# A change to a kernel

A Trainium2 kernel in Tile for eight cores. Each change is traced through the code before it is run; then its result is given, and at the end why.

## The inputs

From the reference program:

~~~python
kernel_name = 'mk_seq_preln_d1_jaxref_r4_b929b8'
~~~

The reference program's inputs, by name, type and shape, before any split over the cores:

~~~text
L0_attn_x: bfloat16 [4, 2048, 256]
L0_attn_W_in: bfloat16 [1024, 256]
L0_attn_conv_w: bfloat16 [512, 1, 4]
L0_attn_conv_b: bfloat16 [512]
L0_attn_W_x: bfloat16 [33, 512]
L0_attn_W_dt: bfloat16 [512, 1]
L0_attn_b_dt: bfloat16 [512]
L0_attn_A_log: bfloat16 [16]
L0_attn_D: bfloat16 [512]
L0_attn_W_out: bfloat16 [256, 512]
L0_ffn_w1_w: bfloat16 [1024, 256]
L0_ffn_w1_s: bfloat16 [1024]
L0_ffn_w2_w: bfloat16 [1024, 256]
L0_ffn_w2_s: bfloat16 [1024]
L0_ffn_h1_w: bfloat16 [1024, 1024]
L0_ffn_h1_s: bfloat16 [1024]
L0_ffn_h2_w: bfloat16 [1024, 1024]
L0_ffn_h2_s: bfloat16 [1024]
L0_ffn_w3_w: bfloat16 [256, 1024]
L0_ffn_w3_s: bfloat16 [256]
~~~

## The kernel

This version passes the check below.

~~~python
import concourse.bass as bass
import concourse.tile as tile
from concourse import mybir
from concourse.masks import make_identity
BF = mybir.dt.bfloat16
F32 = mybir.dt.float32
ALU = mybir.AluOpType
ACTF = mybir.ActivationFunctionType
ENG = mybir.EngineType
CORES = [list(range(8))]
CHUNKS = (256, 512, 512, 512, 256)
TM = max(CHUNKS)
STARTS = tuple(sum(CHUNKS[:i]) for i in range(len(CHUNKS)))
def input_shard_spec():
    eight = ("core_a", "core_b", "hbm")
    return {
        "L0_ffn_w1_w": (eight, None),
        "L0_ffn_w1_s": (eight,),
        "L0_ffn_w2_w": (eight, None),
        "L0_ffn_w2_s": (eight,),
        "L0_ffn_h1_w": (eight, None),
        "L0_ffn_h1_s": (eight,),
        "L0_ffn_h2_w": (eight, None),
        "L0_ffn_h2_s": (eight,),
        "L0_ffn_w3_w": (eight, None),
        "L0_ffn_w3_s": (eight,),
        "L0_attn_W_out": (eight, None),
        "L0_attn_W_dt": ("hbm", None),
        "L0_attn_b_dt": ("hbm",),
        "L0_attn_D": ("hbm",),
    }
def kernel(tc, ins, outs):
    nc = tc.nc
    out = outs[0]
    x = ins["L0_attn_x"]
    pid = nc.partition_id()
    half = pid % 2
    batch = pid // 2
    with (
        tc.sbuf_pool(name="const", bufs=1) as cp,
        tc.sbuf_pool(name="work", bufs=2) as wp,
        tc.sbuf_pool(name="scan", bufs=2) as sp,
        tc.psum_pool(name="pmisc", bufs=5) as pm,
        tc.psum_pool(name="py", bufs=1) as py,
        tc.tile_pool(name="dram", bufs=2, space=bass.MemoryType.DRAM) as dp,
    ):
        ident = cp.tile([128, 128], BF, name="ident")
        mhalf = cp.tile([128, 4], F32, name="mhalf")
        wn = cp.tile([128, 6, 256], BF, name="wn")
        wx = cp.tile([33, 4, 128], BF, name="wx")
        cw = cp.tile([128, 4, 4], BF, name="cw")
        cb = cp.tile([128, 4], BF, name="cb")
        wdt = cp.tile([33, 256], BF, name="wdt")
        bdt = cp.tile([128, 2], BF, name="bdt")
        alog = cp.tile([128, 16], BF, name="alog")
        dsk = cp.tile([128, 2], BF, name="dsk")
        aneg = cp.tile([128, 16], F32, name="aneg")
        winT = cp.tile([128, 2, 6, 128], BF, name="winT")
        wxT = cp.tile([128, 4, 33], BF, name="wxT")
        cwf = cp.tile([128, 4, 4], F32, name="cwf")
        cbf = cp.tile([128, 4], F32, name="cbf")
        bdtf = cp.tile([128, 2], F32, name="bdtf")
        dskf = cp.tile([128, 2], F32, name="dskf")
        cdiag = cp.tile([128, 4, 4, 128], BF, name="cdiag")
        ddiag = cp.tile([128, 2, 128], BF, name="ddiag")
        state = cp.tile([128, 32, 2], F32, name="state")
        warm = cp.tile([128, 1], F32, name="warm")
        halo = cp.tile([128, 4, 4], BF, name="halo")
        xts = {}
        own = half * 256
        oth = 256 - half * 256
        def load_x(c):
            T, t0 = CHUNKS[c], STARTS[c]
            xt = wp.tile([128, TM // 128, 256], BF, name="xt", tag="xt")
            nc.sync.dma_start(
                out=xt[:, : T // 128, :],
                in_=x[bass.ds(batch, 1), t0 : t0 + T, :].rearrange("o (j p) d -> p (o j) d", p=128),
            )
            xts[c] = xt
        WSPEC = (
            ("w1", 128, 256, "yall"),
            ("w2", 128, 256, "yc"),
            ("W_out", 32, 512, "yy"),
            ("h1", 128, 1024, "hh0"),
            ("h2", 128, 1024, "g1"),
            ("w3", 32, 1024, "wnat"),
        )
        wnat = {}
        sc5 = cp.tile([128, 5], BF, name="sc5")
        scf = cp.tile([128, 5], F32, name="scf")
        def setup_loads():
            nc.vector.memset(sc5[:], 0.0)
            nc.vector.memset(wdt[:], 0.0)
            nc.vector.memset(mhalf[:], -0.5)
            nc.vector.memset(state[:], 0.0)
            nc.vector.memset(warm[:], 0.0)
            make_identity(nc, ident[:])
            load_x(0)
            w_in = ins["L0_attn_W_in"]
            for i, off in enumerate((own, oth, 512 + half * 256)):
                nc.sync.dma_start(
                    out=wn[:, 2 * i : 2 * i + 2, :],
                    in_=w_in[bass.ds(off, 256), :].rearrange("(k p) c -> p k c", p=128),
                )
            for nm, rows, cols, tag in WSPEC:
                t = wp.tile([128, 1024], BF, name="wnat", tag=tag, bufs=1)
                src = ins["L0_attn_W_out" if nm == "W_out" else f"L0_ffn_{nm}_w"]
                nc.sync.dma_start(out=t[:rows, :cols], in_=src[:, :])
                wnat[nm] = t
            nc.sync.dma_start(out=bdt[:], in_=ins["L0_attn_b_dt"][:].rearrange("(k p) -> p k", p=128))
            load_x(1)
            for i, off in enumerate((own, oth)):
                nc.gpsimd.dma_start(
                    out=cw[:, 2 * i : 2 * i + 2, :],
                    in_=ins["L0_attn_conv_w"][bass.ds(off, 256), :, :].rearrange("(k p) o t -> p k (o t)", p=128),
                )
                nc.scalar.dma_start(
                    out=wx[:, 2 * i : 2 * i + 2, :],
                    in_=ins["L0_attn_W_x"][:, bass.ds(off, 256)].rearrange("r (k p) -> r k p", p=128),
                )
            nc.scalar.activation(warm[:], warm[:], ACTF.Silu)
        def late_loads():
            for i, off in enumerate((own, oth)):
                nc.gpsimd.dma_start(
                    out=cb[:, 2 * i : 2 * i + 2],
                    in_=ins["L0_attn_conv_b"][bass.ds(off, 256)].rearrange("(k p) -> p k", p=128),
                )
            for j, (nm, rows) in enumerate((("w1", 128), ("w2", 128), ("h1", 128), ("h2", 128), ("w3", 32))):
                nc.gpsimd.dma_start(out=sc5[:rows, j : j + 1], in_=ins[f"L0_ffn_{nm}_s"][:].unsqueeze(1))
            nc.gpsimd.dma_start(out=wdt[32:33, :], in_=ins["L0_attn_W_dt"][:, :].rearrange("e o -> o e"))
            nc.gpsimd.dma_start(out=dsk[:], in_=ins["L0_attn_D"][:].rearrange("(k p) -> p k", p=128))
            nc.gpsimd.dma_start(out=alog[:], in_=ins["L0_attn_A_log"][:].unsqueeze(0).to_broadcast([128, 16]))
        def setup_weights():
            for g in range(2):
                for k in range(2):
                    pt = pm.tile([128, 3, 128], BF, name="pt", tag="m")
                    for j in range(3):
                        nc.tensor.transpose(pt[:, j, :], wn[:, 3 * g + j, 128 * k : 128 * k + 128], ident[:])
                    nc.scalar.copy(winT[:, k, 3 * g : 3 * g + 3, :], pt[:])
        def setup_wx():
            pt = pm.tile([128, 4, 64], BF, name="pt", tag="m")
            for j in range(4):
                nc.tensor.transpose(pt[:, j, :33], wx[:, j, :], ident[:33, :33])
            nc.scalar.copy(wxT[:], pt[:, :, :33])
        def setup_conv():
            nc.vector.tensor_copy(cwf[:], cw[:])
            for e in range(4):
                for k in range(4):
                    nc.vector.tensor_scalar_mul(cdiag[:, e, k, :], ident[:], cwf[:, e, k : k + 1])
            nc.vector.tensor_copy(cbf[:], cb[:])
            nc.vector.tensor_copy(bdtf[:], bdt[:])
        def setup_d():
            nc.vector.tensor_copy(dskf[:], dsk[:])
            for e in range(2):
                nc.vector.tensor_scalar_mul(ddiag[:, e, :], ident[:], dskf[:, e : e + 1])
        def setup_a():
            nc.scalar.activation(aneg[:], alog[:], ACTF.Exp)
            nc.scalar.mul(aneg[:], aneg[:], -1.0)
        NW1, NH, NW3, NWO = 256, 1024, 256, 128
        o_w1, o_w2, o_wo = 0, NW1, 2 * NW1
        o_h1 = 2 * NW1 + NWO
        o_h2 = o_h1 + NH
        o_w3 = o_h2 + NH
        NTOT = o_w3 + NW3
        wall = cp.tile([128, 8, NTOT], BF, name="wall")
        def weights():
            wmine = wp.tile([128, NTOT], BF, name="wmine", tag="oall", bufs=1)
            nc.vector.tensor_copy(scf[:], sc5[:])
            offs = {"w1": o_w1, "w2": o_w2, "W_out": o_wo, "h1": o_h1, "h2": o_h2, "w3": o_w3}
            scol = {"w1": 0, "w2": 1, "h1": 2, "h2": 3, "w3": 4}
            for nm, rows, cols, _ in WSPEC:
                t = wnat[nm]
                if nm in scol:
                    j = scol[nm]
                    nc.vector.tensor_scalar_mul(t[:rows, :cols], t[:rows, :cols], scf[:rows, j : j + 1])
                else:
                    nc.vector.tensor_scalar_mul(t[:rows, :cols], t[:rows, :cols], 0.5)
                nb = cols // 128
                pt = pm.tile([128, nb, rows], BF, name="pt", tag="m")
                for j in range(nb):
                    nc.tensor.transpose(pt[:, j, :], t[:rows, 128 * j : 128 * j + 128], ident[:rows, :rows])
                off = offs[nm]
                nc.vector.tensor_copy(wmine[:, off : off + nb * rows].rearrange("p (j r) -> p j r", r=rows), pt[:])
                yield
            with tc.collective(replica_groups=CORES, shared_outs=[wall[:]], sems=1) as cc:
                (recv,) = cc.sems
                cc.remote_dma_broadcast_einops(wall[:], wmine[:], remote_sem=recv, repeat="R p f -> S p R f")
                cc.wait_inc(recv, 16, acquire=[wall[:]])
        def ln_stats(src):
            n = len(src)
            st = wp.tile([128, 4, 6], F32, name="lnst", tag="lnst")
            mv = wp.tile([128, 4, 2], F32, name="lnmv", tag="lnmv")
            rs = wp.tile([128, 4, 1], F32, name="lnrs", tag="lnrs")
            p = src[0].shape[0]
            for j in range(n):
                nc.vector.bn_stats(st[:p, j, :], src[j])
            for j in range(n):
                nc.vector.bn_aggr(mv[:p, j, :], st[:p, j, :])
            nc.vector.tensor_scalar_add(rs[:p, :n, :], mv[:p, :n, 1:2], 1e-5)
            return mv, rs
        def ln_pow(st, src):
            rs, p, n = st[1], src[0].shape[0], len(src)
            nc.gpsimd.tensor_tensor(rs[:p, :n, :], rs[:p, :n, :], mhalf[:p, :n].unsqueeze(2), ALU.pow)
        def ln_norm(src, dst, st):
            mv, rs = st
            p = src[0].shape[0]
            for j in range(len(src)):
                nc.vector.tensor_scalar(dst[j], src[j], mv[:p, j, 0:1], rs[:p, j, :], ALU.subtract, ALU.mult)
        class A:
            def __init__(self, c):
                self.c, self.T = c, CHUNKS[c]
            def stats(self):
                n = self.T // 128
                xt = xts.pop(self.c)
                self.src = [xt[:, j, :] for j in range(n)]
                self.st = ln_stats(self.src)
            def pow(self):
                ln_pow(self.st, self.src)
            def norm(self):
                T, n = self.T, self.T // 128
                xn = wp.tile([128, TM // 128, 256], BF, name="xn", tag="xn", bufs=1)
                ln_norm(self.src, [xn[:, j, :] for j in range(n)], self.st)
                self.xnT = wp.tile([128, 2, TM], BF, name="xnT", tag="xnT")
                pt = pm.tile([128, 2, TM], BF, name="pt", tag="m")
                for j in range(n):
                    for k in range(2):
                        nc.tensor.transpose(
                            pt[:, k, 128 * j : 128 * j + 128], xn[:, j, 128 * k : 128 * k + 128], ident[:]
                        )
                nc.scalar.copy(self.xnT[:, :, :T], pt[:, :, :T])
            def inproj(self):
                T = self.T
                self.xpad = xpad = wp.tile([128, 4, TM + 4], BF, name="xpad", tag="xpad", bufs=1)
                if self.c == 0:
                    nc.vector.memset(xpad[:, :, 0:4], 0.0)
                else:
                    nc.scalar.copy(xpad[:, :, 0:4], halo[:])
                for e in range(4):
                    pp = pm.tile([128, TM], F32, name="pp", tag="m")
                    for k in range(2):
                        nc.tensor.matmul(
                            pp[:, :T], lhsT=winT[:, k, e, :], rhs=self.xnT[:, k, :T], start=k == 0, stop=k == 1
                        )
                    nc.scalar.copy(xpad[:, e, 4 : T + 4], pp[:, :T])
                nc.scalar.copy(halo[:], xpad[:, :, T : T + 4])
            def conv(self):
                T = self.T
                self.xc = wp.tile([128, 4, TM], BF, name="xc", tag="xc")
                for e in range(4):
                    pp = pm.tile([128, TM], F32, name="pp", tag="m")
                    for k in range(4):
                        nc.tensor.matmul(
                            pp[:, :T],
                            lhsT=cdiag[:, e, k, :],
                            rhs=self.xpad[:, e, k + 1 : k + 1 + T],
                            start=k == 0,
                            stop=k == 3,
                        )
                    nc.scalar.activation(self.xc[:, e, :T], pp[:, :T], ACTF.Silu, bias=cbf[:, e : e + 1])
            def ssm_(self):
                T = self.T
                ps = pm.tile([33, TM], F32, name="ps", tag="m")
                for e in range(4):
                    nc.tensor.matmul(
                        ps[:, :T], lhsT=wxT[:, e, :], rhs=self.xc[:, e, :T], start=e == 0, stop=e == 3
                    )
                self.ssm = ssm = wp.tile([33, TM], BF, name="ssm", tag="ssm")
                nc.scalar.copy(ssm[:, :T], ps[:, :T])
                self.bcd = dp.tile([32, T], BF, name="bcd", tag="bcd")
                nc.sync.dma_start(out=self.bcd[:, :], in_=ssm[0:32, :T])
                self.bb, self.cc = [], []
                self.bcast(0)
            def dt_(self):
                T, ssm = self.T, self.ssm
                self.dt = wp.tile([128, 2, TM + 2], BF, name="dt", tag="dt")
                nc.vector.memset(self.dt[:, :, 0:2], 1e30)
                for e in range(2):
                    pp = pm.tile([128, TM], F32, name="pp", tag="m")
                    nc.tensor.matmul(
                        pp[:, :T], lhsT=wdt[:, 128 * e : 128 * e + 128], rhs=ssm[:, :T], start=True, stop=True
                    )
                    nc.scalar.activation(self.dt[:, e, 2 : T + 2], pp[:, :T], ACTF.Softplus, bias=bdtf[:, e : e + 1])
            def bcast(self, q):
                T = self.T
                for lst, nm, r in ((self.bb, "bb", 4 * q), (self.cc, "cc_", 16 + 4 * q)):
                    dst = wp.tile([128, 4, TM], BF, name=nm, tag=nm, bufs=6 if nm == "bb" else 5)
                    nc.sync.dma_start(
                        out=dst[:, :, :T],
                        in_=self.bcd[r : r + 4, :].unsqueeze(0).to_broadcast([128, 4, T]),
                    )
                    lst.append(dst)
            def dtx_(self):
                T = self.T
                self.dtx = wp.tile([128, 2, TM], BF, name="dtx", tag="dtx")
                nc.vector.tensor_tensor(
                    self.dtx[:, :, :T], self.dt[:, :, 2 : T + 2], self.xc[:, 0:2, :T], ALU.mult
                )
        class S:
            def __init__(self, a):
                self.a, self.c, self.T = a, a.c, a.T
                self.av, self.hv = {}, {}
            def exps(self, i):
                T = self.T
                t = sp.tile([128, 4 * (TM + 2)], BF, name="a", tag="a", bufs=5)
                for d in range(2):
                    nc.scalar.activation(
                        t[:, 2 * d * (T + 2) : 2 * (d + 1) * (T + 2)].rearrange("p (e t) -> p e t", e=2),
                        self.a.dt[:, :, : T + 2],
                        ACTF.Exp,
                        scale=aneg[:, 2 * i + d : 2 * i + d + 1],
                    )
                self.av[i] = t
            def rows(self, i):
                return self.hv[i][:, : 4 * (self.T + 2)].rearrange("p (d e t) -> p d e t", d=2, e=2)
            def head(self, i):
                self.hv[i] = sp.tile([128, 4 * (TM + 2)], BF, name="h", tag="h", bufs=4)
                nc.gpsimd.tensor_copy(
                    self.rows(i)[:, :, :, 0:2].rearrange("p d e t -> p (d e) t"),
                    state[:, 4 * i : 4 * i + 4, :],
                )
            def yinit(self):
                T, a = self.T, self.a
                self.yp = yp = py.tile([128, 2, TM], F32, name="yp", tag="yp")
                for e in range(2):
                    for k in range(2):
                        nc.tensor.matmul(
                            yp[:, e, :T], lhsT=winT[:, k, 4 + e, :], rhs=a.xnT[:, k, :T], start=k == 0, stop=False
                        )
                    nc.tensor.matmul(yp[:, e, :T], lhsT=ddiag[:, e, :], rhs=a.xc[:, e, :T], start=False, stop=False)
            def scan(self, i, mid=None, split=False):
                T, q, r = self.T, i // 2, 2 * (i % 2)
                a, h, v = self.av.pop(i), self.hv[i], self.rows(i)
                nc.vector.tensor_tensor(
                    v[:, :, :, 2 : T + 2],
                    self.a.bb[q][:, r : r + 2, :T].unsqueeze(2).to_broadcast([128, 2, 2, T]),
                    self.a.dtx[:, :, :T].unsqueeze(1).to_broadcast([128, 2, 2, T]),
                    ALU.mult,
                )
                if mid and not split:
                    mid()
                cuts = (0, 2, 4) if split else (0, 4)
                for r0, r1 in zip(cuts, cuts[1:]):
                    w = slice(r0 * (T + 2), r1 * (T + 2))
                    nc.vector.tensor_tensor_scan(h[:, w], a[:, w], h[:, w], 0.0, ALU.mult, ALU.add)
                    if mid and split and r0 == 0:
                        mid()
            def outc(self, i, mid=None, dve=False):
                T, q, r = self.T, i // 2, 2 * (i % 2)
                v = self.rows(i)
                if STARTS[self.c] + T < 2048:
                    nc.gpsimd.tensor_copy(
                        state[:, 4 * i : 4 * i + 4, 1:2],
                        v[:, :, :, T + 1 : T + 2].rearrange("p d e t -> p (d e) t"),
                    )
                for d in range(2):
                    eng = nc.vector if dve and d else nc.gpsimd
                    eng.tensor_tensor(
                        v[:, d, :, 2 : T + 2],
                        v[:, d, :, 2 : T + 2],
                        self.a.cc[q][:, r + d, :T].unsqueeze(1).to_broadcast([128, 2, T]),
                        ALU.mult,
                    )
                    if mid and d == 0:
                        mid()
            def dsum(self, i):
                T, v = self.T, self.rows(i)
                for e in range(2):
                    for d in range(2):
                        nc.tensor.matmul(
                            self.yp[:, e, :T], lhsT=ident[:], rhs=v[:, d, e, 2 : T + 2], start=False, stop=(i == 7 and d == 1)
                        )
                self.hv.pop(i)
            def gate_act(self):
                T = self.T
                self.th = wp.tile([128, 2, TM], F32, name="th", tag="th", bufs=1)
                nc.scalar.activation(self.th[:, :, :T], self.yp[:, :, :T], ACTF.Tanh, scale=0.5)
            def gate_mul(self):
                T, ts = self.T, self.T // 8
                self.yy = wp.tile([128, 8, 2, ts], BF, name="yy", tag="yy", bufs=1)
                for e in range(2):
                    nc.vector.scalar_tensor_tensor(
                        self.yy[:, :, e, :],
                        self.th[:, e, :T].rearrange("p (s i) -> p s i", s=8),
                        1.0,
                        self.yp[:, e, :T].rearrange("p (s i) -> p s i", s=8),
                        ALU.add,
                        ALU.mult,
                    )
        class F:
            def __init__(self, s, tag="px"):
                self.c, self.T, self.yy, self.tag = s.c, s.T, s.yy, tag
                self.ts, self.nt = self.T // 8, self.T // 2
                self.nm, self.rows = max(1, self.nt // 128), min(128, self.nt)
            def send(self):
                ts, pid_ = self.ts, pid
                self.yall = wp.tile([128, 8, 2, ts], BF, name="yall", tag="yall", bufs=1)
                with tc.collective(replica_groups=CORES, shared_outs=[self.yall[:]], sems=1) as cc:
                    (recv,) = cc.sems
                    inc = cc.remote_dma_broadcast_einops(
                        self.yall[:].rearrange("p r k i -> p (r k i)"),
                        self.yy[:].rearrange("p s k i -> p (s k i)"),
                        remote_sem=recv,
                        rearrange="R p (S f) -> S p (R f)",
                    )
                    cc.wait_inc(recv, inc, acquire=[self.yall[:]])
                t0 = STARTS[self.c]
                self.xr = wp.tile([128, TM // 256, 256], BF, name="xr", tag="xr")
                for b in range(4):
                    p0, m = (b * ts) % 128, (b * ts) // 128
                    nc.sync.dma_start(out=self.xr[p0 : p0 + ts, m, :], in_=x[b, bass.ds(t0 + pid * ts, ts), :])
            def outproj(self):
                nt, rows = self.nt, self.rows
                yv = self.yall[:].rearrange("p (b h) k i -> p b h k i", h=2)
                yc = wp.tile([128, 4, 256], BF, name="yc", tag="yc", bufs=1)
                for r in range(4):
                    nc.vector.tensor_copy(
                        yc[:, r, :nt].rearrange("p (b i) -> p b i", b=4), yv[:, :, r // 2, r % 2, :]
                    )
                self.px = px = py.tile([128, TM // 256, 256], F32, name="px", tag=self.tag)
                for m in range(self.nm):
                    for r in range(4):
                        nc.tensor.matmul(
                            px[:rows, m, :],
                            lhsT=yc[:, r, 128 * m : 128 * m + rows],
                            rhs=wall[:, :, o_wo + 32 * r : o_wo + 32 * r + 32],
                            start=r == 0 and m == 0,
                            stop=False,
                            skip_group_check=True,
                        )
                    nc.tensor.matmul(
                        px[:rows, m, :],
                        lhsT=ident[:rows, :rows],
                        rhs=self.xr[:rows, m, :],
                        start=False,
                        stop=True,
                        skip_group_check=True,
                    )
            def stats(self):
                self.src = [self.px[: self.rows, m, :] for m in range(self.nm)]
                self.st = ln_stats(self.src)
            def pow(self):
                ln_pow(self.st, self.src)
            def norm(self):
                nt, rows = self.nt, self.rows
                xn = wp.tile([128, TM // 256, 256], BF, name="xn2", tag="xn2", bufs=1)
                ln_norm(self.src, [xn[:rows, m, :] for m in range(self.nm)], self.st)
                self.zT = wp.tile([128, 2, 256], BF, name="zT", tag="zT", bufs=1)
                pt = pm.tile([128, 2, 256], BF, name="ptf", tag="m")
                for m in range(self.nm):
                    for k in range(2):
                        nc.tensor.transpose(
                            pt[:, k, 128 * m : 128 * m + rows],
                            xn[:rows, m, 128 * k : 128 * k + 128],
                            ident[:rows, :rows],
                        )
                nc.scalar.copy(self.zT[:, :, :nt], pt[:, :, :nt])
            def glu(self):
                nt = self.nt
                self.sg = wp.tile([128, 8, 256], BF, name="sg", tag="hh0", bufs=1)
                self.z2 = wp.tile([128, 8, 256], BF, name="z2", tag="g1", bufs=1)
                for o in range(0, 8, 2):
                    for dst, off in ((self.sg, o_w1), (self.z2, o_w2)):
                        pz = pm.tile([128, 2, 256], F32, name="pz", tag="m")
                        for q in range(2):
                            for k in range(2):
                                nc.tensor.matmul(
                                    pz[:, q, :nt],
                                    lhsT=wall[:, o + q, off + 128 * k : off + 128 * k + 128],
                                    rhs=self.zT[:, k, :nt],
                                    start=k == 0,
                                    stop=k == 1,
                                )
                        if dst is self.sg:
                            nc.scalar.activation(dst[:, o : o + 2, :nt], pz[:, :, :nt], ACTF.Silu)
                        else:
                            nc.scalar.copy(dst[:, o : o + 2, :nt], pz[:, :, :nt])
            def gmul(self):
                v = slice(0, 8)
                nc.vector.tensor_tensor(
                    self.z2[:, v, : self.nt], self.z2[:, v, : self.nt], self.sg[:, v, : self.nt], ALU.mult
                )
                self.src_ = self.z2
            def hid(self, l):
                nt, off = self.nt, (o_h1, o_h2)[l]
                dst = wp.tile([128, 8, 256], BF, name=f"hh{l}", tag=("hh0", "g1")[l], bufs=1)
                for o2 in range(4):
                    pz = pm.tile([128, 2, 256], F32, name="pz", tag="m")
                    for q in range(2):
                        for k in range(8):
                            nc.tensor.matmul(
                                pz[:, q, :nt],
                                lhsT=wall[:, 2 * o2 + q, off + 128 * k : off + 128 * k + 128],
                                rhs=self.src_[:, k, :nt],
                                start=k == 0,
                                stop=k == 7,
                            )
                    nc.scalar.activation(dst[:, 2 * o2 : 2 * o2 + 2, :nt], pz[:, :, :nt], ACTF.Gelu)
                    yield
                self.src_ = dst
            def w3(self):
                rows, nm = self.rows, self.nm
                for m in range(nm):
                    for k in range(8):
                        nc.tensor.matmul(
                            self.px[:rows, m, :],
                            lhsT=self.src_[:, k, 128 * m : 128 * m + rows],
                            rhs=wall[:, :, o_w3 + 32 * k : o_w3 + 32 * k + 32],
                            start=False,
                            stop=k == 7,
                            skip_group_check=True,
                        )
                self.osend = wp.tile([128, nm, 256], BF, name="osend", tag="osend", bufs=1)
                nc.scalar.copy(self.osend[:rows], self.px[:rows, :nm, :])
            def finish(self):
                nm, ts, T = self.nm, self.ts, self.T
                oall = wp.tile([128, 8, nm, 256], BF, name="oall", tag="oall", bufs=1)
                with tc.collective(replica_groups=CORES, shared_outs=[oall[:]], sems=1) as cc:
                    (recv,) = cc.sems
                    inc = cc.remote_dma_broadcast_einops(
                        oall[:].rearrange("p r m d -> p r (m d)"),
                        self.osend[:].rearrange("p m d -> p (m d)"),
                        remote_sem=recv,
                        repeat="R p f -> S p R f",
                    )
                    cc.wait_inc(recv, inc, acquire=[oall[:]])
                t0 = STARTS[self.c]
                for b in range(4):
                    p0, m = (b * ts) % 128, (b * ts) // 128
                    nc.sync.dma_start(
                        out=out[b, t0 : t0 + T, :].rearrange("(r i) d -> i r d", r=8),
                        in_=oall[p0 : p0 + ts, :, m, :],
                    )
        def run(gen, k=None):
            while k is None or k > 0:
                try:
                    next(gen)
                except StopIteration:
                    return
                if k is not None:
                    k -= 1
        n = len(CHUNKS)
        with tc.manual_schedule():
            setup_loads()
            a = A(0)
            a.stats()
            a.pow()
            late_loads()
            setup_weights()
            a.norm()
            setup_conv()
            setup_wx()
            a.inproj()
            a.conv()
            w = weights()
            run(w, 3)
            a.ssm_()
            run(w, 3)
            for q in (1, 2, 3):
                a.bcast(q)
            setup_d()
            a.dt_()
            run(w)
            a.dtx_()
            s = S(a)
            setup_a()
            s.head(0)
            for i in range(3):
                s.exps(i)
            f_old = s_old = None
            for c in range(n - 1):
                more = c + 2 < n
                nxt = A(c + 1)
                f = None
                if f_old:
                    f_old.w3()
                s.head(1)
                s.scan(0)
                if s_old:
                    s_old.outc(7)
                if s_old:
                    s_old.dsum(7)
                    s_old.gate_act()
                s.exps(3)
                nxt.stats()
                s.head(2)
                s.scan(1, s_old.gate_mul if s_old else None)
                if s_old:
                    f = F(s_old)
                def mid1():
                    nxt.pow()
                    if f:
                        f.send()
                s.outc(0, mid1)
                s.yinit()
                s.dsum(0)
                s.exps(4)
                nxt.norm()
                if f:
                    f.outproj()
                s.head(3)
                s.scan(2, f.stats if f else None, split=True)
                s.outc(1, f.pow if f else None)
                if f_old:
                    f_old.finish()
                if more:
                    load_x(c + 2)
                nxt.inproj()
                s.exps(5)
                s.dsum(1)
                if f:
                    f.norm()
                s.head(4)
                s.scan(3)
                s.outc(2)
                nxt.conv()
                s.dsum(2)
                if f:
                    f.glu()
                s.head(5)
                s.scan(4)
                if f:
                    f.gmul()
                s.outc(3)
                nxt.ssm_()
                nxt.dt_()
                s.dsum(3)
                s.exps(6)
                s.exps(7)
                ns = S(nxt)
                ns.exps(0)
                if f:
                    g1 = f.hid(0)
                    run(g1, 2)
                nxt.bcast(1)
                s.head(6)
                s.scan(5)
                s.outc(4)
                s.dsum(4)
                nxt.dtx_()
                if f:
                    run(g1)
                ns.exps(1)
                nxt.bcast(2)
                s.head(7)
                s.scan(6)
                s.outc(5)
                s.dsum(5)
                if f:
                    g2 = f.hid(1)
                    run(g2, 2)
                nxt.bcast(3)
                ns.head(0)
                s.scan(7)
                s.outc(6)
                s.dsum(6)
                if f:
                    run(g2)
                ns.exps(2)
                s_old, s, f_old = s, ns, f
            f_old.w3()
            s_old.outc(7, dve=True)
            s_old.dsum(7)
            s_old.gate_act()
            s.exps(3)
            s.head(1)
            s.scan(0)
            f_old.finish()
            s.head(2)
            s.scan(1, s_old.gate_mul)
            f = F(s_old)
            f.send()
            s.outc(0)
            s.outc(1)
            s.yinit()
            s.dsum(0)
            s.dsum(1)
            s.exps(4)
            s.head(3)
            s.scan(2)
            f.outproj()
            s.head(4)
            s.scan(3, f.stats, split=True)
            f.pow()
            s.outc(2)
            s.dsum(2)
            s.exps(5)
            s.exps(6)
            f.norm()
            f.glu()
            s.head(5)
            s.scan(4)
            s.outc(3)
            s.dsum(3)
            s.exps(7)
            s.head(6)
            s.scan(5)
            f.gmul()
            s.outc(4)
            s.dsum(4)
            g1 = f.hid(0)
            run(g1, 1)
            s.head(7)
            s.scan(6)
            s.outc(5)
            s.dsum(5)
            run(g1, 1)
            s.scan(7)
            s.outc(6)
            s.dsum(6)
            run(g1, 1)
            s.outc(7, dve=True)
            run(g1)
            s.dsum(7)
            s.gate_act()
            s.gate_mul()
            g = F(s, "yp")
            g.send()
            g2 = f.hid(1)
            run(g2, 2)
            g.outproj()
            g.stats()
            g.pow()
            run(g2)
            f.w3()
            g.norm()
            f.finish()
            g.glu()
            g.gmul()
            run(g.hid(0))
            run(g.hid(1))
            g.w3()
            g.finish()
~~~

## The check

Each version is built for the chip and then run in the instruction-level simulator with its race detector on. The run must end, and the outputs must be finite and agree with the reference within bounds. A version can fail by a data race, a semaphore race, a deadlock, NaN or inf, wrong values, a read of memory that it has not written, or a refusal by the build. The simulator fills memory that was never written with NaN and refuses most reads of bytes that still belong to an earlier tile. Tile gives a tile its slot at its first write; tiles of one tag take their slots in the order in which the code first writes them, while other ready work may be reordered; a deadlock over slots is found when the kernel is built.

## Change 1, to the kernel above

~~~diff
--- before.py
+++ after.py
@@ -8,7 +8,7 @@
 ACTF = mybir.ActivationFunctionType
 ENG = mybir.EngineType
 CORES = [list(range(8))]
-CHUNKS = (256, 512, 512, 512, 256)
+CHUNKS = (384, 512, 512, 384, 256)
 TM = max(CHUNKS)
 STARTS = tuple(sum(CHUNKS[:i]) for i in range(len(CHUNKS)))
 def input_shard_spec():
@@ -83,7 +83,7 @@
             ("W_out", 32, 512, "yy"),
             ("h1", 128, 1024, "hh0"),
             ("h2", 128, 1024, "g1"),
-            ("w3", 32, 1024, "wnat"),
+            ("w3", 32, 1024, "th"),
         )
         wnat = {}
         sc5 = cp.tile([128, 5], BF, name="sc5")
@@ -107,7 +107,6 @@
                 src = ins["L0_attn_W_out" if nm == "W_out" else f"L0_ffn_{nm}_w"]
                 nc.sync.dma_start(out=t[:rows, :cols], in_=src[:, :])
                 wnat[nm] = t
-            nc.sync.dma_start(out=bdt[:], in_=ins["L0_attn_b_dt"][:].rearrange("(k p) -> p k", p=128))
             load_x(1)
             for i, off in enumerate((own, oth)):
                 nc.gpsimd.dma_start(
@@ -118,6 +117,8 @@
                     out=wx[:, 2 * i : 2 * i + 2, :],
                     in_=ins["L0_attn_W_x"][:, bass.ds(off, 256)].rearrange("r (k p) -> r k p", p=128),
                 )
+            for j, (nm, rows) in enumerate((("w1", 128), ("w2", 128), ("h1", 128))):
+                nc.scalar.dma_start(out=sc5[:rows, j : j + 1], in_=ins[f"L0_ffn_{nm}_s"][:].unsqueeze(1))
             nc.scalar.activation(warm[:], warm[:], ACTF.Silu)
         def late_loads():
             for i, off in enumerate((own, oth)):
@@ -125,11 +126,21 @@
                     out=cb[:, 2 * i : 2 * i + 2],
                     in_=ins["L0_attn_conv_b"][bass.ds(off, 256)].rearrange("(k p) -> p k", p=128),
                 )
-            for j, (nm, rows) in enumerate((("w1", 128), ("w2", 128), ("h1", 128), ("h2", 128), ("w3", 32))):
-                nc.gpsimd.dma_start(out=sc5[:rows, j : j + 1], in_=ins[f"L0_ffn_{nm}_s"][:].unsqueeze(1))
+            for j, (nm, rows) in enumerate((("h2", 128), ("w3", 32))):
+                nc.gpsimd.dma_start(out=sc5[:rows, j + 3 : j + 4], in_=ins[f"L0_ffn_{nm}_s"][:].unsqueeze(1))
             nc.gpsimd.dma_start(out=wdt[32:33, :], in_=ins["L0_attn_W_dt"][:, :].rearrange("e o -> o e"))
+            nc.gpsimd.dma_start(out=bdt[:], in_=ins["L0_attn_b_dt"][:].rearrange("(k p) -> p k", p=128))
             nc.gpsimd.dma_start(out=dsk[:], in_=ins["L0_attn_D"][:].rearrange("(k p) -> p k", p=128))
             nc.gpsimd.dma_start(out=alog[:], in_=ins["L0_attn_A_log"][:].unsqueeze(0).to_broadcast([128, 16]))
+        def scale_weights():
+            nc.gpsimd.tensor_copy(scf[:], sc5[:])
+            for nm, rows, cols, _ in WSPEC:
+                t = wnat[nm]
+                if nm == "W_out":
+                    nc.gpsimd.tensor_scalar_mul(t[:rows, :cols], t[:rows, :cols], 0.5)
+                else:
+                    j = ("w1", "w2", "h1", "h2", "w3").index(nm)
+                    nc.gpsimd.tensor_scalar_mul(t[:rows, :cols], t[:rows, :cols], scf[:rows, j : j + 1])
         def setup_weights():
             for g in range(2):
                 for k in range(2):
@@ -165,16 +176,9 @@
         wall = cp.tile([128, 8, NTOT], BF, name="wall")
         def weights():
             wmine = wp.tile([128, NTOT], BF, name="wmine", tag="oall", bufs=1)
-            nc.vector.tensor_copy(scf[:], sc5[:])
             offs = {"w1": o_w1, "w2": o_w2, "W_out": o_wo, "h1": o_h1, "h2": o_h2, "w3": o_w3}
-            scol = {"w1": 0, "w2": 1, "h1": 2, "h2": 3, "w3": 4}
             for nm, rows, cols, _ in WSPEC:
                 t = wnat[nm]
-                if nm in scol:
-                    j = scol[nm]
-                    nc.vector.tensor_scalar_mul(t[:rows, :cols], t[:rows, :cols], scf[:rows, j : j + 1])
-                else:
-                    nc.vector.tensor_scalar_mul(t[:rows, :cols], t[:rows, :cols], 0.5)
                 nb = cols // 128
                 pt = pm.tile([128, nb, rows], BF, name="pt", tag="m")
                 for j in range(nb):
@@ -190,22 +194,25 @@
             n = len(src)
             st = wp.tile([128, 4, 6], F32, name="lnst", tag="lnst")
             mv = wp.tile([128, 4, 2], F32, name="lnmv", tag="lnmv")
-            rs = wp.tile([128, 4, 1], F32, name="lnrs", tag="lnrs")
+            rs = wp.tile([128, 4, 2], F32, name="lnrs", tag="lnrs")
             p = src[0].shape[0]
             for j in range(n):
                 nc.vector.bn_stats(st[:p, j, :], src[j])
             for j in range(n):
                 nc.vector.bn_aggr(mv[:p, j, :], st[:p, j, :])
-            nc.vector.tensor_scalar_add(rs[:p, :n, :], mv[:p, :n, 1:2], 1e-5)
+            nc.vector.tensor_scalar_add(rs[:p, :n, 0:1], mv[:p, :n, 1:2], 1e-5)
             return mv, rs
         def ln_pow(st, src):
-            rs, p, n = st[1], src[0].shape[0], len(src)
-            nc.gpsimd.tensor_tensor(rs[:p, :n, :], rs[:p, :n, :], mhalf[:p, :n].unsqueeze(2), ALU.pow)
+            mv, rs = st
+            p, n = src[0].shape[0], len(src)
+            nc.gpsimd.tensor_tensor(rs[:p, :n, 0:1], rs[:p, :n, 0:1], mhalf[:p, :n].unsqueeze(2), ALU.pow)
+            nc.gpsimd.tensor_tensor(rs[:p, :n, 1:2], mv[:p, :n, 0:1], rs[:p, :n, 0:1], ALU.mult)
+            nc.gpsimd.tensor_scalar_mul(rs[:p, :n, 1:2], rs[:p, :n, 1:2], -1.0)
         def ln_norm(src, dst, st):
-            mv, rs = st
+            rs = st[1]
             p = src[0].shape[0]
             for j in range(len(src)):
-                nc.vector.tensor_scalar(dst[j], src[j], mv[:p, j, 0:1], rs[:p, j, :], ALU.subtract, ALU.mult)
+                nc.scalar.activation(dst[j], src[j], ACTF.Identity, bias=rs[:p, j, 1:2], scale=rs[:p, j, 0:1])
         class A:
             def __init__(self, c):
                 self.c, self.T = c, CHUNKS[c]
@@ -298,7 +305,7 @@
         class S:
             def __init__(self, a):
                 self.a, self.c, self.T = a, a.c, a.T
-                self.av, self.hv = {}, {}
+                self.av, self.hv, self.shared = {}, {}, set()
             def exps(self, i):
                 T = self.T
                 t = sp.tile([128, 4 * (TM + 2)], BF, name="a", tag="a", bufs=5)
@@ -313,11 +320,20 @@
             def rows(self, i):
                 return self.hv[i][:, : 4 * (self.T + 2)].rearrange("p (d e t) -> p d e t", d=2, e=2)
             def head(self, i):
-                self.hv[i] = sp.tile([128, 4 * (TM + 2)], BF, name="h", tag="h", bufs=4)
+                self.hv[i] = sp.tile([128, 4 * (TM + 2)], BF, name="h", tag="h", bufs=5)
                 nc.gpsimd.tensor_copy(
                     self.rows(i)[:, :, :, 0:2].rearrange("p d e t -> p (d e) t"),
                     state[:, 4 * i : 4 * i + 4, :],
                 )
+            def share(self, i):
+                T, q, r = self.T, i // 2, 2 * (i % 2) + 1
+                nc.gpsimd.tensor_tensor(
+                    self.rows(i)[:, 1, :, 2 : T + 2],
+                    self.a.bb[q][:, r, :T].unsqueeze(1).to_broadcast([128, 2, T]),
+                    self.a.dtx[:, :, :T],
+                    ALU.mult,
+                )
+                self.shared.add(i)
             def yinit(self):
                 T, a = self.T, self.a
                 self.yp = yp = py.tile([128, 2, TM], F32, name="yp", tag="yp")
@@ -330,10 +346,11 @@
             def scan(self, i, mid=None, split=False):
                 T, q, r = self.T, i // 2, 2 * (i % 2)
                 a, h, v = self.av.pop(i), self.hv[i], self.rows(i)
+                m = 1 if i in self.shared else 2
                 nc.vector.tensor_tensor(
-                    v[:, :, :, 2 : T + 2],
-                    self.a.bb[q][:, r : r + 2, :T].unsqueeze(2).to_broadcast([128, 2, 2, T]),
-                    self.a.dtx[:, :, :T].unsqueeze(1).to_broadcast([128, 2, 2, T]),
+                    v[:, :m, :, 2 : T + 2],
+                    self.a.bb[q][:, r : r + m, :T].unsqueeze(2).to_broadcast([128, m, 2, T]),
+                    self.a.dtx[:, :, :T].unsqueeze(1).to_broadcast([128, m, 2, T]),
                     ALU.mult,
                 )
                 if mid and not split:
@@ -390,7 +407,8 @@
             def __init__(self, s, tag="px"):
                 self.c, self.T, self.yy, self.tag = s.c, s.T, s.yy, tag
                 self.ts, self.nt = self.T // 8, self.T // 2
-                self.nm, self.rows = max(1, self.nt // 128), min(128, self.nt)
+                self.nm = 1 if self.nt <= 128 else 2
+                self.rows = self.nt // self.nm
             def send(self):
                 ts, pid_ = self.ts, pid
                 self.yall = wp.tile([128, 8, 2, ts], BF, name="yall", tag="yall", bufs=1)
@@ -406,7 +424,7 @@
                 t0 = STARTS[self.c]
                 self.xr = wp.tile([128, TM // 256, 256], BF, name="xr", tag="xr")
                 for b in range(4):
-                    p0, m = (b * ts) % 128, (b * ts) // 128
+                    p0, m = (b * ts) % self.rows, (b * ts) // self.rows
                     nc.sync.dma_start(out=self.xr[p0 : p0 + ts, m, :], in_=x[b, bass.ds(t0 + pid * ts, ts), :])
             def outproj(self):
                 nt, rows = self.nt, self.rows
@@ -421,7 +439,7 @@
                     for r in range(4):
                         nc.tensor.matmul(
                             px[:rows, m, :],
-                            lhsT=yc[:, r, 128 * m : 128 * m + rows],
+                            lhsT=yc[:, r, rows * m : rows * m + rows],
                             rhs=wall[:, :, o_wo + 32 * r : o_wo + 32 * r + 32],
                             start=r == 0 and m == 0,
                             stop=False,
@@ -449,7 +467,7 @@
                 for m in range(self.nm):
                     for k in range(2):
                         nc.tensor.transpose(
-                            pt[:, k, 128 * m : 128 * m + rows],
+                            pt[:, k, rows * m : rows * m + rows],
                             xn[:rows, m, 128 * k : 128 * k + 128],
                             ident[:rows, :rows],
                         )
@@ -503,7 +521,7 @@
                     for k in range(8):
                         nc.tensor.matmul(
                             self.px[:rows, m, :],
-                            lhsT=self.src_[:, k, 128 * m : 128 * m + rows],
+                            lhsT=self.src_[:, k, rows * m : rows * m + rows],
                             rhs=wall[:, :, o_w3 + 32 * k : o_w3 + 32 * k + 32],
                             start=False,
                             stop=k == 7,
@@ -511,7 +529,7 @@
                         )
                 self.osend = wp.tile([128, nm, 256], BF, name="osend", tag="osend", bufs=1)
                 nc.scalar.copy(self.osend[:rows], self.px[:rows, :nm, :])
-            def finish(self):
+            def finish(self, engs=(nc.sync,) * 4):
                 nm, ts, T = self.nm, self.ts, self.T
                 oall = wp.tile([128, 8, nm, 256], BF, name="oall", tag="oall", bufs=1)
                 with tc.collective(replica_groups=CORES, shared_outs=[oall[:]], sems=1) as cc:
@@ -525,8 +543,8 @@
                     cc.wait_inc(recv, inc, acquire=[oall[:]])
                 t0 = STARTS[self.c]
                 for b in range(4):
-                    p0, m = (b * ts) % 128, (b * ts) // 128
-                    nc.sync.dma_start(
+                    p0, m = (b * ts) % self.rows, (b * ts) // self.rows
+                    engs[b].dma_start(
                         out=out[b, t0 : t0 + T, :].rearrange("(r i) d -> i r d", r=8),
                         in_=oall[p0 : p0 + ts, :, m, :],
                     )
@@ -545,6 +563,7 @@
             a.stats()
             a.pow()
             late_loads()
+            scale_weights()
             setup_weights()
             a.norm()
             setup_conv()
@@ -554,18 +573,18 @@
             w = weights()
             run(w, 3)
             a.ssm_()
-            run(w, 3)
             for q in (1, 2, 3):
                 a.bcast(q)
             setup_d()
             a.dt_()
-            run(w)
+            run(w, 3)
             a.dtx_()
             s = S(a)
             setup_a()
             s.head(0)
             for i in range(3):
                 s.exps(i)
+            run(w)
             f_old = s_old = None
             for c in range(n - 1):
                 more = c + 2 < n
@@ -612,6 +631,7 @@
                 s.head(4)
                 s.scan(3)
                 s.outc(2)
+                s.share(4)
                 nxt.conv()
                 s.dsum(2)
                 if f:
@@ -635,6 +655,7 @@
                 s.head(6)
                 s.scan(5)
                 s.outc(4)
+                s.share(6)
                 s.dsum(4)
                 nxt.dtx_()
                 if f:
@@ -729,4 +750,4 @@
             run(g.hid(0))
             run(g.hid(1))
             g.w3()
-            g.finish()
+            g.finish((nc.sync, nc.scalar, nc.gpsimd, nc.sync))
~~~

### Trace

1. The diff in order.
 - `CHUNKS = (384, 512, 512, 384, 256)`: T per chunk, STARTS 0, 384, 896, 1408, 1792.
 - w3's raw weights move from tag `wnat` to tag `th`.
 - The `bdt` load moves to the gpsimd queue in `late_loads`. `sc5` columns 0-2 load on scalar, 3-4 on gpsimd.
 - New `scale_weights` does the `scf` copy and the scaling on gpsimd; the vector code for it leaves `weights`.
 - `lnrs` grows to [128,4,2]. `ln_pow` adds two gpsimd operations. `ln_norm` becomes a ScalarE Identity.
 - `h` bufs go from 4 to 5. New `share(i)` writes d=1 of an `h` tile, and `scan` then writes only d=0.
 - `F`: `nm` and `rows` are redefined, `128 * m` becomes `rows * m` for yc, pt and src_, and `128` becomes `self.rows` for xr and oall.
 - `finish` takes a tuple of DMA engines. The calls of `run(w, 3)` and `run(w)` move later.

2. Chunk arithmetic. 384+512+512+384+256 = 2048, so the sequence is covered. For T=384: ts=48, nt=192, nm=2, rows=96. For T=512: ts=64, nt=256, nm=2, rows=128. For T=256: nt=128, nm=1, rows=128. In `A`, T=384 gives n=3, which fits the four rows of xt, xn and lnst. TM stays 512.

3. Do xr and yc agree at rows=96? b=0..3 gives b*ts = 0, 48, 96, 144, hence p0 = 0, 48, 0, 48 and m = 0, 0, 1, 1. yc column b*48+i is split at 96 by `rows * m`, which is the same mapping. `xr[:96, 0:2]` is fully written by four DMAs. It closes.

4. Does the px accumulation still clear properly? px is [128,2,256] F32, 2 KiB, one bank. Only m=0, r=0 has start; M=96 covers quadrants 0 to 2. By the Trainium skill's PSUM page, that clears the bank's bits over every quadrant written, so the m=1 columns overwrite first and then add. m=1 uses the same 96 partitions. The f.norm transposes write 96 columns at 0 and 96, even counts at even offsets; `zT[:, :, :192]` reads exactly these. Closed.

5. Space. Padded to 32 bytes: the const pool is 60736, with wall 8*2944*2 = 47104. The work pool without `wnat` is 109984: bb 24576, cc_ 20480, oall 8192, xc 8192, hh0 and g1 8192 together, and the remainder 40352. The scan pool: a is 4*514*2 = 4112, padded 4128, times 5 = 20640, and h is the same. The sum is 212000. About 212,800 bytes can be used, so about 800 bytes remain. PSUM is 5 + 2 + 1 = 8 banks, unchanged. It fits, narrowly.

6. Who writes sc5, bdt and scf before their reads? The sc5 memset and all five loads precede `scale_weights` in program order. The full copy to scf reads columns whose rows 32-127 for w3 hold the memset zero. bdt is loaded in `late_loads`, before `setup_conv` copies it to bdtf. wnat tiles are SBUF, so gpsimd may scale them. Each scale precedes the transposes in `weights`. Tile's tracking carries the cross-engine waits.

7. Could tag `th` with one slot hang? The w3 wnat tile is written in setup and last read by the sixth piece of `weights`, which ends before the main loop. The first `gate_act` writes th only in the loop's second trip. The first F tiles on hh0 and g1 come later than that too. No cycle.

8. `share(4)`: head(4) has claimed the h tile, bb[2] was loaded by bcast(2), and dtx is complete. `r = 2*(4%2)+1 = 1`, row 9 of B. scan(4) has m=1 and writes d=0 from row 8. Every element from 2 to T+2 is written once before `tensor_tensor_scan`. share(6) uses bb[3], r=1, the same way. The tail does not call share, and a fresh S has an empty set, so both halves are written by vector there. Five h slots only loosen the rotation.

9. LayerNorm. rs0 = (var+eps)^-0.5 and rs1 = -(mean*rs0); Identity(x*rs0 + rs1) is the same normalisation. The operands of `ln_pow` are SBUF, legal for gpsimd. ScalarE may read px from PSUM. The f.norm and g.norm calls follow the pow calls. Closed.

10. Do `osend` and `oall` follow rows=96? `self.osend = wp.tile([128, nm, 256], ...)` is written only by `nc.scalar.copy(self.osend[:rows], self.px[:rows, :nm, :])`. The broadcast in `finish` reads `self.osend[:].rearrange("p m d -> p (m d)")`, which is all 128 partitions.
 In the earlier chunk list nt was 128 or 256 and rows always 128, so the write covered the tile. Now chunk 0 has rows=96: partitions 96-127, 1024 bytes each, are read with no write under this tile. Nothing else writes osend; there is no memset.

11. What lies in those bytes? For chunk 0 the slot of tag `osend` (one buffer) has had no writer, so those bytes hold the simulator's fill, NaN. The output DMAs read `oall[p0 : p0 + 48]` with p0 0 or 48, so partitions 96-127 never reach `out`; the outputs would not show it. The read itself remains.
 For chunk 3, again rows=96, the slot held chunk 2's osend, whose 128 rows were written. Rows 96-127 still belong to that earlier tile when the broadcast reads them, and such a read is refused. No order of instructions changes this, since no line writes them.

12. Remaining places. In `finish`, oall is fully named by the collective, and the four output DMAs at T=384 cover i = 0..47 for b = 0..3 with the right m. The final `g.finish` uses sync, scalar and gpsimd for plain stores of SBUF to DRAM, legal on all three. px is read only at `[:96]` by `bn_stats`, w3 and the copy. yy and yall are fully written with ts=48. No second fault appears.

13. Weighing. Space is tight but sums below the limit, and share, the slot moves and the LayerNorm rewrite all close. The certain fault is the broadcast of osend's partitions 96-127, unwritten in chunk 0 and an earlier tile's in chunk 3. It is met at the first `f_old.finish()`, on every schedule. It should be reported as a read of unwritten memory; a NaN report is the less likely form. The forecast is a failure by an unwritten read.

Verdict before the run: it reads memory that it has not written, or goes out of bounds (chance of passing: 7 in 100).

### Result

The version read memory that it had not written, or went out of bounds.

~~~text
concourse.bass_interp.WorkerFailure: Worker process crashed during simulation: 1 (exit code 1), 3 (exit code 1)
Worker 1 raised RuntimeError: Attempt to read data for sbuf tensor osend_1138 (id: 146) accessed memory that's partially uninitialized
(The other workers' errors are in this exception's `raised`, and on stderr.)
~~~

## Trying a fix

Step 10 found it. The message's `osend_1138` is the tile of `w3`, partially uninitialized because `rows` is 96 at T=384 while the broadcast in `finish` reads 128 partitions. Workers 1 and 3 crashed; only worker 1's text is printed. A repair must write partitions 96-127; zeroing leaves the broadcast unchanged.

~~~diff
--- before.py
+++ after.py
@@ -529,4 +529,6 @@
                         )
                 self.osend = wp.tile([128, nm, 256], BF, name="osend", tag="osend", bufs=1)
+                if rows < 128:
+                    nc.vector.memset(self.osend[rows:, :, :], 0.0)
                 nc.scalar.copy(self.osend[:rows], self.px[:rows, :nm, :])
             def finish(self, engs=(nc.sync,) * 4):
~~~

The memset writes partitions 96-127 and the copy 0-95, so the broadcast finds every byte of `osend` written, for chunk 0 and chunk 3 alike. It starts on a quadrant boundary and takes no space. As first write it waits for the slot's earlier broadcast, issued in an earlier `finish`, so no cycle forms. The zeros reach `oall` but no output. The remaining risk is a second fault in the 96-row path or the rewritten LayerNorm, which the early crash hid. Chance of passing: 86 in 100.

The patched version passed the check.

The run confirms that, with partitions 96 to 127 of `osend` zeroed, the broadcasts for chunks 0 and 3 are accepted, and that no second fault shows in the 96-row path or the LayerNorm; the patched version was not run on a chip. The patch cures the read and keeps all of the change. It gives up a little: one more vector write in `w3` for each 96-row chunk, of bytes that no output uses. The try says that a repair must write partitions 96-127, which is stricter than the rule: a broadcast narrowed to the written rows, in its source and its destination alike, would also read no unwritten byte (not run).

## Why change 1 failed

The deciding rule, that most reads of bytes which the tile has not written are refused, the read of this broadcast's source among them, comes from the check's text and the message. Before the change nt was 128 or 256, so rows was always 128 and the copy covered the tile.

On a chip the outputs would likely be unharmed (not run), since the output DMAs never take partitions 96 to 127 of a 96-row chunk. Only the checker objects.

The trace in hindsight. The forecast was right, and steps 10 and 11 decided it.

Step 12's list of the readers of px is incomplete: the Identity in `ln_norm` also reads `self.px[: self.rows, m, :]`, which stays within the 96 rows, so its conclusion holds.

The failing run settles that the build accepts the space total and that the unwritten read is met before any NaN report. The stale bytes of chunk 3 were never met without the memset: the failing version stopped first, and the patched version writes them. Its pass bears out that, with them written, the rest of the change agrees with the reference.

To carry over. When a change makes the written part of a tile smaller than the tile, in partitions or in columns, check every read of it, above all a whole-tile read such as a broadcast source named with `[:]`, against the bytes that are written.
